# A change to a kernel

A Trainium2 kernel in raw Bass. Each change is traced through the code before it is run; then its result is given, and at the end why.

## The kernel

This version passes the check below. Parts that the changes do not touch are left out, as marked.

~~~python
import concourse.bass as bass
from concourse import mybir
from contextlib import ExitStack
B, S, D = 32, 128, 128
R = 16
E = 8
SHARED = 2
GB = 4
N = GB * S
GROUPS = B // GB
PAD = S + 1
EPS = 1e-8
KEEP = 0.8
BIG = 3.0e38
SU = SHARED * 2
WF, WI, WH = 0, 1, 2
W1, W3 = 3, 3 + SU
WR = 3 + 2 * SU
WL = WR + E
BLOCKS = WL + 1
class Step:
    def __init__(self, start, register=None, step=2):
        self.start, self.register, self.step = start, register, step
    def plus(self, n):
        return Step(self.start + n, self.register, self.step)
    @property
    def runs(self):
        return self.register is not None or 0 <= self.start < GROUPS
    @property
    def first(self):
        return self.register is None and self.start == 0
    @property
    def parity(self):
        return self.start % 2
    def count(self, per_group, k):
        if self.register is None:
            return self.start * per_group + k
        return self.register * (self.step * per_group) + (self.start * per_group + k)
def build(nc, xT, condT, fsT, fsR, itok, wfT, bf, wiT, bi, whT, bh, wrT, rbias, s1T, s3T, s2T, r1T, r2T, wlT, fcb,
          c_block, c_sel, c_eye, c_index, c_rank, outT):
    F32, F32R, I32 = mybir.dt.float32, mybir.dt.float32r, mybir.dt.int32
    ALU, ACT, AX = mybir.AluOpType, mybir.ActivationFunctionType, mybir.AxisListType
    with ExitStack() as ctx:
        def sb(name, shape, dt=F32):
            return ctx.enter_context(nc.sbuf_tensor(name, shape, dt))
        def sem(name):
            return ctx.enter_context(nc.semaphore(name))
        w_raw = sb("w_raw", [128, BLOCKS, 128])
        w_hi = sb("w_hi", [128, BLOCKS, 128], F32R)
        w_lo = sb("w_lo", [128, BLOCKS, 128], F32R)
        down = sb("down", [128, SU + E, 128])
        wr_raw = sb("wr_raw", [128, 2, E])
        wr_hi = sb("wr_hi", [128, E], F32R)
        wr_lo = sb("wr_lo", [128, E], F32R)
        cond = sb("cond", [128, B])
        biases = sb("biases", [128, 4])
        route_bias = sb("route_bias", [128, E])
        rank = sb("rank", [128, E])
        index = sb("index", [128, 2])
        block_mask = sb("block_mask", [128, N])
        sel_raw = sb("sel_raw", [128, E, 128])
        sel = sb("sel", [128, E, 128], F32R)
        eye_raw = sb("eye_raw", [128, 128])
        eye = sb("eye", [128, 128], F32R)
        eps_col = sb("eps_col", [128, 1])
        ones = sb("ones", [128, 128])
        scan_mask = sb("scan_mask", [128, GB * PAD])
        tok_i = sb("tok_i", [128, B], I32)
        tok_f = sb("tok_f", [128, B])
        keep = sb("keep", [128, B])
# ... lines 71 to 74 left out
        bias2 = sb("bias2", [128, B])
# ... lines 76 to 124 left out
        bank = [ctx.enter_context(nc.psum_tensor(f"bank{i}", [128, N], F32)) for i in range(8)]
        ACC, ROUTE, LOWRANK, LINEAR = bank[5], bank[6], bank[7], bank[4]
        GATE = (bank[3], bank[7])
        PAIRS = ((bank[3], bank[4]), (bank[7], bank[5]), (bank[0], bank[1]), (bank[2], bank[3]))
        w0_loaded, wup_loaded, down_loaded = sem("w0_loaded"), sem("wup_loaded"), sem("down_loaded")
        small_loaded, consts_loaded = sem("small_loaded"), sem("consts_loaded")
        x_loaded, x_res_loaded = sem("x_loaded"), sem("x_res_loaded")
        v_loaded, u_loaded, out_stored = sem("v_loaded"), sem("u_loaded"), sem("out_stored")
        w0_split, wup_split, consts_ready = sem("w0_split"), sem("wup_split"), sem("consts_ready")
        pads_ready, keep_ready, kept_counted = sem("pads_ready"), sem("keep_ready"), sem("kept_counted")
        setup_step, cond_routed, route_cond_ready = sem("setup_step"), sem("cond_routed"), sem("route_cond_ready")
# ... lines 136 to 146 left out
        shared_mm, silu_ready, h_shared_ready = sem("shared_mm"), sem("silu_ready"), sem("h_shared_ready")
        expert_mm, gate_mm, gelu_ready = sem("expert_mm"), sem("gate_mm"), sem("gelu_ready")
        h_gated_ready, down_mm = sem("h_gated_ready"), sem("down_mm")
        x2_ready, x2_hi_ready, x2_lo_ready = sem("x2_ready"), sem("x2_hi_ready"), sem("x2_lo_ready")
        v_hi_ready, v_lo_ready = sem("v_hi_ready"), sem("v_lo_ready")
        z1_mm, z1_ready, linear_mm, act2_ready = sem("z1_mm"), sem("z1_ready"), sem("linear_mm"), sem("act2_ready")
        x3_ready, out_ready = sem("x3_ready"), sem("out_ready")
        block = ctx.enter_context(nc.Block())
        GATE_STEPS = 24
        SETUP_STEPS = 11
        SMALL = 10
        TURNS = (GROUPS - 4) // 2
        def columns(g, width):
            return bass.ds(g.count(width, 0), width)
        def column(g, per_group, j):
            return bass.ds(g.count(per_group, j), 1)
        @block.sync
        def _(sp):
            def step(g):
                if g.plus(3).runs:
                    sp.wait_ge(x_lo_ready, g.plus(2).count(1, 1))
                    sp.dma_start(x_in[:], xT[:, columns(g.plus(3), N)]).then_inc(x_loaded, 16)
                if g.plus(2).runs:
                    sp.wait_ge(x1_ready, g.plus(1).count(1, 1))
                    sp.dma_start(x_res[:], xT[:, columns(g.plus(2), N)]).then_inc(x_res_loaded, 16)
                if not g.first:
                    sp.wait_ge(out_ready, g.count(1, 0))
                    sp.dma_start(v_in[:], fsT[:, columns(g, GB * R)]).then_inc(v_loaded, 16)
                    for half in range(2):
                        sp.dma_start(u_in[64 * half:64 * half + 64, :],
                                     fsR[columns(g, GB * R), :]).then_inc(u_loaded, 16)
                    sp.dma_start(outT[:, columns(g.plus(-1), N)], out_sb[:]).then_inc(out_stored, 16)
            sp.dma_start(x_in[:], xT[:, 0:N]).then_inc(x_loaded, 16)
            for n, w in enumerate((wfT, wiT, whT)):
                sp.dma_start(w_raw[:, n, :], w).then_inc(w0_loaded, 16)
            sp.dma_start(x_res[:], xT[:, 0:N]).then_inc(x_res_loaded, 16)
            sp.dma_start(w_raw[:, W1:W3, :], s1T).then_inc(wup_loaded, 16)
            sp.dma_start(w_raw[:, W3:WR, :], s3T).then_inc(wup_loaded, 16)
            sp.dma_start(w_raw[:, WR:WL, :], r1T).then_inc(wup_loaded, 16)
            sp.dma_start(w_raw[:, WL, :], wlT).then_inc(wup_loaded, 16)
            sp.dma_start(v_in[:], fsT[:, 0:GB * R]).then_inc(v_loaded, 16)
            for half in range(2):
                sp.dma_start(u_in[64 * half:64 * half + 64, :], fsR[0:GB * R, :]).then_inc(u_loaded, 16)
            sp.dma_start(down[:, 0:SU, :], s2T).then_inc(down_loaded, 16)
            sp.dma_start(down[:, SU:SU + E, :], r2T).then_inc(down_loaded, 16)
            sp.wait_ge(x_lo_ready, 1)
            sp.dma_start(x_in[:], xT[:, N:2 * N]).then_inc(x_loaded, 16)
            sp.wait_ge(x1_ready, 1)
            sp.dma_start(x_res[:], xT[:, N:2 * N]).then_inc(x_res_loaded, 16)
            sp.wait_ge(x_lo_ready, 2)
            sp.dma_start(x_in[:], xT[:, 2 * N:3 * N]).then_inc(x_loaded, 16)
            step(Step(0))
            with sp.Fori(0, TURNS) as turn:
                step(Step(1, turn))
                step(Step(2, turn))
            step(Step(GROUPS - 3))
            step(Step(GROUPS - 2))
            step(Step(GROUPS - 1))
            sp.wait_ge(out_ready, GROUPS)
            sp.dma_start(outT[:, (GROUPS - 1) * N:GROUPS * N], out_sb[:]).then_inc(out_stored, 16)
            sp.wait_ge(out_stored, 16 * (GROUPS + 1))
        @block.scalar
        def _(act):
            act.dma_start(biases[:, 0:1], bf).then_inc(small_loaded, 16)
            act.dma_start(biases[:, 1:2], bi).then_inc(small_loaded, 16)
            act.dma_start(biases[:, 2:3], bh).then_inc(small_loaded, 16)
            act.dma_start(cond[:], condT).then_inc(small_loaded, 16)
            act.dma_start(wr_raw[:], wrT).then_inc(small_loaded, 16)
            act.dma_start(route_bias[:], rbias.partition_broadcast(128)).then_inc(small_loaded, 16)
            act.dma_start(biases[:, 3:4], fcb).then_inc(small_loaded, 16)
            act.dma_start(tok_i[:], itok.partition_broadcast(128)).then_inc(small_loaded, 16)
            act.dma_start(index[:], c_index).then_inc(small_loaded, 16)
            act.dma_start(rank[:], c_rank).then_inc(small_loaded, 16)
            act.dma_start(eye_raw[:], c_eye).then_inc(consts_loaded, 16)
            act.dma_start(sel_raw[:], c_sel).then_inc(consts_loaded, 16)
            act.dma_start(block_mask[:], c_block).then_inc(consts_loaded, 16)
            def gates(g):
                if g.first:
                    act.wait_ge(small_loaded, 16 * SMALL)
                act.wait_ge(gates_mm, g.count(3, 1))
                nc.scalar.activation(forget[:], bank[0][:], ACT.Sigmoid, bias=biases[:, 0:1]).then_inc(forget_ready, 1)
                act.wait_ge(gates_mm, g.count(3, 2))
                if not g.first:
                    act.wait_ge(input_norm_ready, g.count(1, 0))
                nc.scalar.activation(inp[:], bank[1][:], ACT.Sigmoid, bias=biases[:, 1:2]).then_inc(inp_ready, 1)
                act.wait_ge(gates_mm, g.count(3, 3))
                if not g.first:
                    act.wait_ge(new_info_ready, g.count(1, 0))
                nc.scalar.activation(cand[:], bank[2][:], ACT.Identity, bias=biases[:, 2:3]).then_inc(cand_ready, 1)
            def logs(g, before):
                nc.scalar.preload_act_table_set("natural_log_exp_and_others")
                if g.runs:
                    act.wait_ge(gate_sum_ready, g.count(1, 1))
                    nc.scalar.activation(log_sum[:], gate_sum[:], ACT.Ln).then_inc(log_sum_ready, 1)
                    act.wait_ge(log_sum_ready, g.count(1, 1))
                    nc.scalar.activation(inv_sum[:], log_sum[:], ACT.Exp, scale=-1.0).then_inc(inv_sum_ready, 1)
                if before.runs:
                    act.wait_ge(log_scale_ready, before.count(1, 1))
                    nc.scalar.activation(scaling[:], log_scale[:], ACT.Exp).then_inc(scaling_ready, 1)
                    nc.scalar.activation(retained[:].rearrange("p (b s) -> p b s", b=GB),
                                         log_cum[:].rearrange("p (b s) -> p b s", b=GB)[:, :, 1:PAD],
                                         ACT.Exp).then_inc(retained_ready, 1)
                if g.runs:
                    act.wait_ge(forget_norm_ready, g.count(1, 1))
                    if g.first:
                        act.wait_ge(pads_ready, 4)
                    nc.scalar.activation(log_ret[:].rearrange("p (b s) -> p b s", b=GB)[:, :, 1:PAD],
                                         forget_norm[:].rearrange("p (b s) -> p b s", b=GB),
                                         ACT.Ln, bias=eps_col[:, 0:1]).then_inc(log_ret_ready, 1)
            def scores(g):
                nc.scalar.preload_act_table_set("sigmoid_and_others")
                act.wait_ge(logits_ready, g.count(1, 1))
                nc.scalar.activation(score[:], logits[:], ACT.Sigmoid).then_inc(score_ready, 1)
            def shared(g):
                nc.scalar.preload_act_table_set("silu_and_others")
                for s in range(SU):
                    act.wait_ge(shared_mm, g.count(SU, s + 1))
                    if s >= 2 or not g.first:
                        act.wait_ge(h_shared_ready, g.count(SU, s - 1))
                    nc.scalar.activation(silu[s % 2][:], PAIRS[s][0][:], ACT.Silu).then_inc(silu_ready, 1)
            def experts(g, prev):
                for e in range(E):
                    if e == 3:
                        linear(prev)
                    act.wait_ge(expert_mm, g.count(E, e + 1))
                    if e >= 3:
                        act.wait_ge(h_gated_ready, g.count(E, e - 2))
                    elif e == 0 and not g.first:
                        act.wait_ge(h_gated_ready, g.count(E, 0))
                    nc.scalar.activation(gelu[e % 3][:], bank[e % 3][:], ACT.Gelu).then_inc(gelu_ready, 1)
            def linear(g):
                if g.runs:
                    if g.first:
                        act.wait_ge(setup_step, SETUP_STEPS)
                    act.wait_ge(linear_mm, g.count(1, 1))
                    if not g.first:
                        act.wait_ge(x3_ready, g.count(1, 0))
                    for j in range(GB):
                        last = nc.scalar.activation(act2[:, j * S:(j + 1) * S], LINEAR[:, j * S:(j + 1) * S], ACT.Gelu,
                                                    bias=bias2[:, column(g, GB, j)])
                    last.then_inc(act2_ready, 1)
            def step(g):
                scores(g)
                if g.plus(2).runs:
                    gates(g.plus(2))
                shared(g)
                if g.plus(1).runs:
                    logs(g.plus(2), g.plus(1))
                nc.scalar.preload_act_table_set("gelu_and_others")
                experts(g, g.plus(-1))
            nc.scalar.preload_act_table_set("sigmoid_and_others")
            gates(Step(0))
            logs(Step(0), Step(-1))
            logs(Step(-1), Step(0))
            nc.scalar.preload_act_table_set("sigmoid_and_others")
            gates(Step(1))
            logs(Step(1), Step(-1))
# ... lines 304 to 312 left out
        def _(pool):
            nc.gpsimd.memset(ones[:], 1.0).then_inc(consts_ready, 1)
            nc.gpsimd.memset(out_sb[:], 0.0).then_inc(out_stored, 16)
            def split_x(g):
                pool.wait_ge(x_hi_ready, g.count(1, 1))
                nc.gpsimd.tensor_tensor(x_lo[:], x_in[:], x_hi[:].bitcast(F32), ALU.subtract)\
                    .then_inc(x_lo_ready, 1)
            def input_norms(g):
                pool.wait_ge(inv_sum_ready, g.count(1, 1))
                pool.wait_ge(inp_ready, g.count(1, 1))
                nc.gpsimd.tensor_tensor(input_norm[:], inp[:], inv_sum[:], ALU.mult).then_inc(input_norm_ready, 1)
            def new_infos(g):
                pool.wait_ge(input_norm_ready, g.count(1, 1))
                pool.wait_ge(cand_ready, g.count(1, 1))
                if not g.first:
                    pool.wait_ge(scaled_ready, g.count(1, 0))
                nc.gpsimd.tensor_tensor(new_info[:], input_norm[:], cand[:], ALU.mult).then_inc(new_info_ready, 1)
            def scale(g):
                pool.wait_ge(scaling_ready, g.count(1, 1))
                pool.wait_ge(new_info_ready, g.count(1, 1))
                if g.first:
                    pool.wait_ge(pads_ready, 4)
                nc.gpsimd.tensor_tensor(scaled[:].rearrange("p (b s) -> p b s", b=GB)[:, :, 1:PAD],
                                        scaling[:].rearrange("p (b s) -> p b s", b=GB),
                                        new_info[:].rearrange("p (b s) -> p b s", b=GB), ALU.mult)\
                    .then_inc(scaled_ready, 1)
            def residual1(g):
                pool.wait_ge(hidden_ready, g.count(1, 1))
                pool.wait_ge(x_res_loaded, g.count(16, 16))
                nc.gpsimd.tensor_tensor(x1[g.parity][:], hidden[:], x_res[:], ALU.add).then_inc(x1_ready, 1)
                pool.wait_ge(x1_hi_ready, g.count(1, 1))
                nc.gpsimd.tensor_tensor(x1_lo[g.parity][:], x1[g.parity][:], x1_hi[g.parity][:].bitcast(F32),
                                        ALU.subtract).then_inc(x1_lo_ready, 1)
            def output(g):
                if g.runs:
                    pool.wait_ge(act2_ready, g.count(1, 1))
                    pool.wait_ge(x2_ready, g.count(1, 1))
                    nc.gpsimd.tensor_tensor(x3[:], x2[:], act2[:], ALU.add).then_inc(x3_ready, 1)
                    pool.wait_ge(x3_ready, g.count(1, 1))
                    pool.wait_ge(out_stored, g.count(16, 16))
                    if g.first:
                        pool.wait_ge(setup_step, SETUP_STEPS)
                    nc.gpsimd.tensor_tensor(out_sb[:].rearrange("p (b s) -> p b s", b=GB),
                                            x3[:].rearrange("p (b s) -> p b s", b=GB),
                                            gain[:, columns(g, GB)].unsqueeze(2).to_broadcast([128, GB, S]),
                                            ALU.mult).then_inc(out_ready, 1)
            def step(g):
                nxt, after_next = g.plus(1), g.plus(2)
                if after_next.runs:
                    input_norms(after_next)
                if nxt.runs:
                    scale(nxt)
                if after_next.runs:
                    new_infos(after_next)
                if nxt.runs:
                    residual1(nxt)
                if g.plus(3).runs:
                    split_x(g.plus(3))
                if not g.first:
                    output(g.plus(-1))
            split_x(Step(0))
            input_norms(Step(0))
            new_infos(Step(0))
            scale(Step(0))
            split_x(Step(1))
            residual1(Step(0))
            input_norms(Step(1))
            new_infos(Step(1))
            split_x(Step(2))
            step(Step(0))
            with pool.Fori(0, TURNS) as turn:
                step(Step(1, turn))
                step(Step(2, turn))
            step(Step(GROUPS - 3))
            step(Step(GROUPS - 2))
# ... lines 388 to 390 left out
        def _(dve):
            def split_x(g):
                dve.wait_ge(x_loaded, g.count(16, 16))
                if not g.first:
                    dve.wait_ge(gates_mm, g.plus(-1).count(3, 3))
                nc.vector.tensor_copy(x_hi[:], x_in[:]).then_inc(x_hi_ready, 1)
            def seq(t):
                return t[:].rearrange("p (b s) -> p b s", b=GB)
            def gate_total(g):
                dve.wait_ge(forget_ready, g.count(1, 1))
                dve.wait_ge(inp_ready, g.count(1, 1))
                nc.vector.scalar_tensor_tensor(gate_sum[:], forget[:], EPS, inp[:], ALU.add, ALU.add)\
                    .then_inc(gate_sum_ready, 1)
            def normalize(g):
                dve.wait_ge(inv_sum_ready, g.count(1, 1))
                nc.vector.tensor_tensor(forget_norm[:], forget[:], inv_sum[:], ALU.mult).then_inc(forget_norm_ready, 1)
            def retention(g):
                dve.wait_ge(log_ret_ready, g.count(1, 1))
                if g.first:
                    dve.wait_ge(pads_ready, 4)
                if not g.first:
                    dve.wait_ge(retained_ready, g.count(1, 0))
                nc.vector.tensor_tensor_scan(log_cum[:], scan_mask[:], log_ret[:], 0.0, ALU.mult, ALU.add)\
                    .then_inc(log_cum_ready, 1)
                dve.wait_ge(log_cum_ready, g.count(1, 1))
                nc.vector.tensor_tensor(seq(log_scale), seq(log_cum)[:, :, S:PAD].to_broadcast([128, GB, S]),
                                        seq(log_cum)[:, :, 0:S], ALU.subtract).then_inc(log_scale_ready, 1)
            def recurrence(g):
                dve.wait_ge(scaled_ready, g.count(1, 1))
                nc.vector.tensor_tensor_scan(scaled_cum[:], scan_mask[:], scaled[:], 0.0, ALU.mult, ALU.add)\
                    .then_inc(scaled_cum_ready, 1)
                dve.wait_ge(scaled_cum_ready, g.count(1, 1))
                dve.wait_ge(retained_ready, g.count(1, 1))
                if not g.first:
                    dve.wait_ge(x1_ready, g.count(1, 0))
                for j in range(GB):
                    last = nc.vector.scalar_tensor_tensor(
                        hidden[:, j * S:(j + 1) * S], retained[:, j * S:(j + 1) * S], cond[:, column(g, GB, j)],
                        scaled_cum[:, j * PAD + 1:(j + 1) * PAD], ALU.mult, ALU.add)
                last.then_inc(hidden_ready, 1)
            def split_x1(g):
                dve.wait_ge(x1_ready, g.count(1, 1))
                nc.vector.tensor_copy(x1_hi[g.parity][:], x1[g.parity][:]).then_inc(x1_hi_ready, 1)
            def route_logits(g):
                dve.wait_ge(route_mm, g.count(1, 1))
                if g.first:
                    dve.wait_ge(route_cond_ready, 1)
                nc.vector.tensor_tensor(logits[:], ROUTE[:, 0:GB * E], route_cond[:, columns(g, GB * E)], ALU.add)\
                    .then_inc(logits_ready, 1)
            tt = nc.vector.tensor_tensor
            sc = score[:].rearrange("p (b e) -> p b e", b=GB)
            def wide(t):
                return t[:].unsqueeze(2).to_broadcast([128, GB, E])
            def per_expert(t):
                return t[:].unsqueeze(1).to_broadcast([128, GB, E])
            def gate_link(g, done):
                def link(ins, wait=True):
                    nonlocal done
                    ins.then_inc(gate_step, 1)
                    if wait:
                        dve.wait_ge(gate_step, g.count(GATE_STEPS, done))
                    done += 1
                return link
# ... lines 454 to 466 left out
            def choose_second(g):
                link = gate_link(g, 7)
                link(nc.vector.scalar_tensor_tensor(t8["rest"][:], t8["one1"][:], -BIG, t8["biased"][:],
                                                    ALU.mult, ALU.add))
                choose(g, link, "2", "rest")
            def gates_of_chosen(g):
# ... lines 473 to 475 left out
                link(nc.vector.tensor_reduce(t1["denom"][:], t8["kept"][:], AX.X, ALU.add))
                link(nc.vector.tensor_scalar(t1["denom_eps"][:], t1["denom"][:], 1e-9, None, ALU.add), wait=False)
                link(nc.vector.tensor_scalar(t1["valid"][:], t1["denom"][:], 1e-9, None, ALU.is_gt))
                link(nc.vector.reciprocal(t1["inv_denom"][:], t1["denom_eps"][:]), wait=False)
                link(nc.vector.tensor_scalar(t1["fallback"][:], t1["valid"][:], -0.5, 0.5, ALU.mult, ALU.add))
                link(tt(t1["gain_valid"][:], t1["inv_denom"][:], t1["valid"][:], ALU.mult), wait=False)
                link(tt(t8["even"][:], t8["chosen"][:], wide(t1["fallback"]), ALU.mult))
                link(tt(t8["gate_a"][:], t8["kept"][:], wide(t1["gain_valid"]), ALU.mult))
# ... lines 484 to 487 left out
            def gates_out(g):
                dve.wait_ge(gates_T_mm, g.count(1, 1))
                if not g.first:
                    dve.wait_ge(gate_mm, g.plus(-1).count(E, E))
                nc.vector.tensor_copy(gates_T[:], ROUTE[:]).then_inc(gates_T_ready, 1)
            def shared(g, s):
                dve.wait_ge(silu_ready, g.count(SU, s + 1))
                if s == 0 and not g.first:
                    dve.wait_ge(down_mm, g.plus(-1).count(E, E))
                nc.vector.scalar_tensor_tensor(h_shared[:, s, :], silu[s % 2][:], 1.0 / SHARED,
                                               PAIRS[s][1][:], ALU.mult, ALU.mult)\
                    .then_inc(h_shared_ready, 1)
            def expert(g, e):
                dve.wait_ge(gelu_ready, g.count(E, e + 1))
# ... lines 502 to 506 left out
            def residual2(g):
                dve.wait_ge(down_mm, g.count(E, E))
                if not g.first:
                    dve.wait_ge(x3_ready, g.count(1, 0))
                nc.vector.scalar_tensor_tensor(x2[:], ACC[:], 1.0 / 4, x1[g.parity][:], ALU.mult, ALU.add)\
                    .then_inc(x2_ready, 1)
                dve.wait_ge(x2_ready, g.count(1, 1))
                nc.vector.tensor_copy(x2_hi[:], x2[:]).then_inc(x2_hi_ready, 1)
                dve.wait_ge(x2_hi_ready, g.count(1, 1))
                nc.vector.tensor_tensor(x2_lo[:], x2[:], x2_hi[:].bitcast(F32), ALU.subtract).then_inc(x2_lo_ready, 1)
            def split_v(g):
                dve.wait_ge(v_loaded, g.count(16, 16))
# ... lines 519 to 524 left out
            def mask_z1(g):
                if g.runs:
                    dve.wait_ge(z1_mm, g.count(1, 1))
                    nc.vector.tensor_tensor(z1[:], block_mask[:], LOWRANK[:], ALU.mult).then_inc(z1_ready, 1)
            setup = [0]
            def link(ins):
                setup[0] += 1
                ins.then_inc(setup_step, 1)
                dve.wait_ge(setup_step, setup[0])
            nc.vector.memset(eps_col[:], EPS).then_inc(pads_ready, 1)
            nc.vector.memset(log_ret[:], 0.0).then_inc(pads_ready, 1)
            nc.vector.memset(scaled[:], 0.0).then_inc(pads_ready, 1)
            link(nc.vector.memset(scan_mask[:], 1.0))
            nc.vector.memset(seq(scan_mask)[:, :, 0:1], 0.0).then_inc(pads_ready, 1)
            dve.wait_ge(w0_loaded, 48)
            nc.vector.tensor_copy(w_hi[:, 0:W1, :], w_raw[:, 0:W1, :]).then_inc(w0_split, 1)
            split_x(Step(0))
            dve.wait_ge(w0_split, 1)
            nc.vector.tensor_tensor(w_lo[:, 0:W1, :], w_raw[:, 0:W1, :], w_hi[:, 0:W1, :].bitcast(F32), ALU.subtract)\
                .then_inc(w0_split, 1)
            dve.wait_ge(small_loaded, 16 * SMALL)
            nc.vector.tensor_scalar(keep[:], cond[:], KEEP, None, ALU.is_lt).then_inc(keep_ready, 1)
            link(nc.vector.tensor_copy(tok_f[:], tok_i[:]))
            link(nc.vector.tensor_scalar(hit_a[:], tok_f[:], index[:, 0:1], None, ALU.is_equal))
            link(nc.vector.tensor_scalar(hit_b[:], tok_f[:], index[:, 1:2], None, ALU.is_equal))
            link(nc.vector.tensor_tensor(hit_a[:], hit_a[:], hit_b[:], ALU.add))
            link(nc.vector.tensor_scalar(bias2[:], cond[:], biases[:, 3:4], None, ALU.add))
            link(nc.vector.tensor_copy(wr_hi[:], wr_raw[:, 0, :]))
            link(nc.vector.tensor_tensor(wr_lo[:], wr_raw[:, 0, :], wr_hi[:].bitcast(F32), ALU.subtract))
            gate_total(Step(0))
            normalize(Step(0))
            retention(Step(0))
            dve.wait_ge(wup_loaded, 64)
            for a, b in ((W1, WR), (WR, BLOCKS)):
                nc.vector.tensor_copy(w_hi[:, a:b, :], w_raw[:, a:b, :]).then_inc(wup_split, 1)
                dve.wait_ge(wup_split, 1 if a == W1 else 3)
                nc.vector.tensor_tensor(w_lo[:, a:b, :], w_raw[:, a:b, :], w_hi[:, a:b, :].bitcast(F32), ALU.subtract)\
                    .then_inc(wup_split, 1)
                if a == W1:
                    recurrence(Step(0))
                    split_x(Step(1))
                    split_x1(Step(0))
            dve.wait_ge(kept_counted, 1)
            link(nc.vector.tensor_scalar(all_zero[:], bank[6][:, 0:B], 0.0, None, ALU.is_equal))
            link(nc.vector.tensor_tensor(hit_b[:], all_zero[:], hit_a[:], ALU.mult))
            dve.wait_ge(cond_routed, 1)
            nc.vector.tensor_copy(route_cond[:], bank[7][:, 0:B * E]).then_inc(route_cond_ready, 1)
            nc.vector.tensor_tensor(gain[:], hit_b[:], keep[:], ALU.max).then_inc(keep_ready, 1)
            dve.wait_ge(keep_ready, 2)
            dve.wait_ge(route_cond_ready, 1)
            link(nc.vector.tensor_scalar(gain[:], gain[:], 1.0, None, ALU.add))
            assert setup[0] == SETUP_STEPS
            dve.wait_ge(consts_loaded, 48)
            dve.wait_ge(consts_ready, 1)
            nc.vector.tensor_copy(eye[:], eye_raw[:]).then_inc(consts_ready, 1)
            nc.vector.tensor_copy(sel[:], sel_raw[:]).then_inc(consts_ready, 1)
            nc.vector.memset(gate_parts[:].bitcast(F32), 0.0).then_inc(consts_ready, 1)
            dve.wait_ge(consts_ready, 4)
            gate_total(Step(1))
            normalize(Step(1))
            retention(Step(1))
            split_x(Step(2))
            route_logits(Step(0))
            def step(g):
                nxt, after_next, prev = g.plus(1), g.plus(2), g.plus(-1)
                choose_first(g)
                if not g.first:
                    split_v(prev)
                if after_next.runs:
                    gate_total(after_next)
                choose_second(g)
                shared(g, 0)
                shared(g, 1)
                shared(g, 2)
                shared(g, 3)
                gates_of_chosen(g)
                if after_next.runs:
                    normalize(after_next)
                if not g.first:
                    mask_z1(prev)
                gates_out(g)
                if after_next.runs:
                    retention(after_next)
                for e in range(E):
                    expert(g, e)
                    if e == 1 and nxt.runs:
                        recurrence(nxt)
                    if e == 3 and nxt.runs:
                        split_x1(nxt)
                    if e == 4 and g.plus(3).runs:
                        split_x(g.plus(3))
                if nxt.runs:
                    route_logits(nxt)
                residual2(g)
# ... lines 619 to 628 left out
        def _(pe):
            def split_product(out, w, hi, lo, start=True, stop=True):
                nc.tensor.matmul(out, w_hi[:, w, :], hi, start=start, stop=False)
                nc.tensor.matmul(out, w_lo[:, w, :], hi, start=False, stop=False)
                return nc.tensor.matmul(out, w_hi[:, w, :], lo, start=False, stop=stop)
            def gates(g):
                if g.first:
                    pe.wait_ge(w0_split, 2)
                elif g.start <= 2:
                    pe.wait_ge(cand_ready, g.start)
                else:
                    pe.wait_ge(gelu_ready, g.plus(-3).count(E, E))
                pe.wait_ge(x_hi_ready, g.count(1, 1))
                pe.wait_ge(x_lo_ready, g.count(1, 1))
                for n in (WF, WI, WH):
                    split_product(bank[n][:], n, x_hi[:], x_lo[:]).then_inc(gates_mm, 1)
            def route(g):
                pe.wait_ge(x1_hi_ready, g.count(1, 1))
                pe.wait_ge(x1_lo_ready, g.count(1, 1))
                if g.first:
                    pe.wait_ge(route_cond_ready, 1)
                else:
                    pe.wait_ge(gates_T_ready, g.count(1, 0))
                for j in range(GB):
                    out = ROUTE[:, j * E:(j + 1) * E]
                    hi, lo = (t[g.parity][:, j * S:(j + 1) * S] for t in (x1_hi, x1_lo))
                    nc.tensor.matmul(out, hi, wr_hi[:], start=True, stop=False)
                    nc.tensor.matmul(out, hi, wr_lo[:], start=False, stop=False)
                    last = nc.tensor.matmul(out, lo, wr_hi[:], start=False, stop=True)
                last.then_inc(route_mm, 1)
            def shared(g):
                if g.first:
                    pe.wait_ge(wup_split, 4)
                for s in range(SU):
                    if s == 0 and not g.first:
                        pe.wait_ge(h_gated_ready, g.count(E, 0))
                    elif s == 1 and not g.first:
                        pe.wait_ge(x2_ready, g.count(1, 0))
                    elif s == 2:
                        if g.plus(2).runs:
# ... lines 669 to 671 left out
                    elif s == 3:
                        pe.wait_ge(silu_ready, g.count(SU, 1))
                    hi, lo = x1_hi[g.parity][:], x1_lo[g.parity][:]
                    split_product(PAIRS[s][0][:], W1 + s, hi, lo)
                    split_product(PAIRS[s][1][:], W3 + s, hi, lo).then_inc(shared_mm, 1)
            def transpose_gates(g):
                pe.wait_ge(gate_parts_ready, g.count(1, 1))
                if g.first:
                    pe.wait_ge(consts_ready, 4)
                for j in range(GB):
                    last = nc.tensor.matmul(ROUTE[:, j * S:(j + 1) * S], gate_parts[:, j, :], eye[:],
                                            start=True, stop=True)
                last.then_inc(gates_T_mm, 1)
            def low_rank(g):
                if g.runs:
                    pe.wait_ge(x2_lo_ready, g.count(1, 1))
                    pe.wait_ge(v_lo_ready, g.count(1, 1))
                    if g.plus(1).runs:
                        pe.wait_ge(silu_ready, g.plus(1).count(SU, 2))
                    v = v_parts[:].rearrange("p h k -> p (h k)")
                    nc.tensor.matmul(LOWRANK[:], v, x2_hi[:], start=True, stop=False)
                    nc.tensor.matmul(LOWRANK[:], v, x2_lo[:], start=False, stop=True).then_inc(z1_mm, 1)
            def linear(g):
                if g.runs:
                    if g.plus(1).runs:
                        pe.wait_ge(h_shared_ready, g.plus(1).count(SU, 1))
                    split_product(LINEAR[:], WL, x2_hi[:], x2_lo[:], stop=False)
                    pe.wait_ge(z1_ready, g.count(1, 1))
                    pe.wait_ge(u_loaded, g.count(32, 32))
                    nc.tensor.matmul(LINEAR[:], u_in[:], z1[:], start=False, stop=True).then_inc(linear_mm, 1)
            def up(g, e):
                if e < 3:
                    if e == 0:
                        pe.wait_ge(h_shared_ready, g.count(SU, SU))
                else:
                    pe.wait_ge(gelu_ready, g.count(E, e - 2))
                split_product(bank[e % 3][:], WR + e, x1_hi[g.parity][:], x1_lo[g.parity][:]).then_inc(expert_mm, 1)
            def spread_gate(g, e):
                if e == 0:
                    pe.wait_ge(gates_T_ready, g.count(1, 1))
                if e == 1 and not g.first:
                    pe.wait_ge(z1_ready, g.count(1, 0))
                if e >= 2:
                    pe.wait_ge(h_gated_ready, g.count(E, e - 1))
                nc.tensor.matmul(GATE[e % 2][:], sel[:, e, :], gates_T[:], start=True, stop=True).then_inc(gate_mm, 1)
            def shared_down(g):
                if g.first:
                    pe.wait_ge(down_loaded, 32)
                else:
                    pe.wait_ge(x2_ready, g.count(1, 0))
                pe.wait_ge(h_shared_ready, g.count(SU, SU))
                for s in range(SU):
                    nc.tensor.matmul(ACC[:], down[:, s, :], h_shared[:, s, :], start=(s == 0), stop=False)
            def expert_down(g, e):
                pe.wait_ge(h_gated_ready, g.count(E, e + 1))
                nc.tensor.matmul(ACC[:], down[:, SU + e, :], h_gated[e % 3][:], start=False, stop=(e == E - 1))\
                    .then_inc(down_mm, 1)
            def step(g):
                prev = g.plus(-1)
                if g.plus(2).runs:
                    gates(g.plus(2))
                shared(g)
                if not g.first:
                    low_rank(prev)
                shared_down(g)
                if not g.first:
                    linear(prev)
                up(g, 0)
                transpose_gates(g)
                up(g, 1)
                spread_gate(g, 0)
                for e in range(E):
                    if e + 2 < E:
                        up(g, e + 2)
                    if e + 1 < E:
                        spread_gate(g, e + 1)
                    elif g.plus(1).runs:
                        route(g.plus(1))
                    expert_down(g, e)
            gates(Step(0))
            pe.wait_ge(keep_ready, 1)
            pe.wait_ge(consts_ready, 1)
            nc.tensor.matmul(bank[6][:, 0:B], ones[:], keep[:], start=True, stop=True).then_inc(kept_counted, 1)
            for b in range(B):
                last = nc.tensor.matmul(bank[7][:, b * E:(b + 1) * E], cond[:, b:b + 1].to_broadcast([128, 128]),
                                        wr_raw[:, 1, :], start=True, stop=True)
            last.then_inc(cond_routed, 1)
            gates(Step(1))
            route(Step(0))
            step(Step(0))
            with pe.Fori(0, TURNS) as turn:
                step(Step(1, turn))
                step(Step(2, turn))
# ... lines 765 to 769 left out
_OUT = (D, B * S)
def kernel(x, cond_1024, fside_Bx1x1024x16_0, itok_B_14_1018, L0_cond_W_f, L0_cond_b_f, L0_cond_W_i, L0_cond_b_i,
# ... lines 772 to 775 left out
    from concourse.bass_utils import run_bass_kernel_spmd
    def lay(a, *axes):
        a = np.asarray(a)
        return np.ascontiguousarray(a.transpose(*axes) if axes else a)
# ... lines 780 to 784 left out
    block_mask = np.where(sequence[:, None] == np.arange(N)[None, :] // S, f(1.0 / (D * R)), f(0)).astype(f)
    sel = np.zeros((128, E, 128), f)
    for e in range(E):
        sel[e, e, :] = 1
        sel[E + e, e, :] = 1
    arrays = {
        "xT": lay(np.asarray(x).reshape(B * S, D), 1, 0),
        "condT": lay(cond_1024, 1, 0),
        "fsT": lay(fside[:, 0], 1, 0, 2).reshape(D, B * R),
        "fsR": lay(fside[:, 0], 0, 2, 1).reshape(B * R, D),
        "itok": lay(itok_B_14_1018),
        "wfT": lay(L0_cond_W_f, 1, 0), "bf": lay(L0_cond_b_f).reshape(D, 1),
        "wiT": lay(L0_cond_W_i, 1, 0), "bi": lay(L0_cond_b_i).reshape(D, 1),
        "whT": lay(L0_cond_W_h, 1, 0), "bh": lay(L0_cond_b_h).reshape(D, 1),
        "wrT": lay(np.asarray(L1_cond_W_router).reshape(E, 2, D), 2, 1, 0),
        "rbias": lay(L1_cond_router_bias),
        "s1T": lay(s_w1.reshape(SU, 128, D), 2, 0, 1),
        "s3T": lay(s_w3.reshape(SU, 128, D), 2, 0, 1),
        "s2T": lay(s_w2.reshape(SHARED, D, 2, 128), 3, 0, 2, 1).reshape(128, SU, D),
        "r1T": lay(L1_cond_r_w1, 2, 0, 1),
        "r2T": lay(L1_cond_r_w2, 2, 0, 1),
        "wlT": lay(L2_cond_W, 1, 0), "fcb": lay(L2_cond_fc_bias).reshape(D, 1),
        "c_block": block_mask,
        "c_sel": sel,
        "c_eye": np.eye(128, dtype=f),
        "c_index": np.stack([k, k - D], 1).astype(f),
        "c_rank": np.ascontiguousarray(np.broadcast_to((E - np.arange(E)).astype(f), (128, E))),
    }
    nc = bacc.Bacc("TRN2", target_bir_lowering=False, num_devices=1)
    args = [nc.dram_tensor(f"in_{n}", a.shape, mybir.dt.from_np(a.dtype), kind="ExternalInput").ap()
            for n, a in arrays.items()]
    out = nc.dram_tensor("out_T", _OUT, mybir.dt.float32, kind="ExternalOutput").ap()
    build(nc, *args, out)
    r = run_bass_kernel_spmd(nc, [{f"in_{n}": a for n, a in arrays.items()}], core_ids=[0])
    outT = r.results[0]["out_T"]
    return np.ascontiguousarray(np.asarray(outT).reshape(D, B, S).transpose(1, 2, 0))
~~~

## The check

Each version is built for the chip and then run in the instruction-level simulator with its race detector on. The run must end, and the outputs must be finite and agree with the reference within bounds. A version can fail by a data race, a semaphore race, a deadlock, NaN or inf, wrong values, a read of memory that it has not written, or a refusal by the build. The simulator fills memory that was never written with NaN and refuses most reads of bytes that still belong to an earlier tile. The race detector takes semaphore waits and drains, with what follows from them, as order. Queue order serves between TensorE's matmuls and transposes, except in the row-tile case below; on another engine it does not order a compute instruction's write after an earlier compute instruction's read, whatever the distance. It also counts as data races, when nothing orders them, two engines on one PSUM bank and 32-partition quadrant, reads included; two matmuls from different row tiles of one tiling mode into one bank and quadrant; and two Pool instructions in which different Q7 cores both read or both write the same 16 partitions, the cores being counted from each operand's start partition. A wait on an engine's compute instruction covers its earlier compute instructions. Most reads of SBUF or PSUM bytes last written under another tensor's name are refused, padding included.

## Change 1, to the kernel above

~~~diff
--- before.py
+++ after.py
@@ -36,8 +36,9 @@
         if self.register is None:
             return self.start * per_group + k
         return self.register * (self.step * per_group) + (self.start * per_group + k)
-def build(nc, xT, condT, fsT, fsR, itok, wfT, bf, wiT, bi, whT, bh, wrT, rbias, s1T, s3T, s2T, r1T, r2T, wlT, fcb,
-          c_block, c_sel, c_eye, c_index, c_rank, outT):
+COND, BIASES, ROUTER, ROUTE_BIAS, INDEX, RANK = 0, B, B + 4, B + 4 + 2 * E, B + 4 + 3 * E, B + 6 + 3 * E
+SMALL = RANK + E
+def build(nc, xT, small_in, fsT, fsR, itok, gatesT, s1T, s3T, s2T, r1T, r2T, wlT, c_block, c_sel, c_eye, outT):
     F32, F32R, I32 = mybir.dt.float32, mybir.dt.float32r, mybir.dt.int32
     ALU, ACT, AX = mybir.AluOpType, mybir.ActivationFunctionType, mybir.AxisListType
     with ExitStack() as ctx:
@@ -49,14 +50,16 @@
         w_hi = sb("w_hi", [128, BLOCKS, 128], F32R)
         w_lo = sb("w_lo", [128, BLOCKS, 128], F32R)
         down = sb("down", [128, SU + E, 128])
-        wr_raw = sb("wr_raw", [128, 2, E])
+        small = sb("small", [128, SMALL])
+        wr_raw = small[:, ROUTER:ROUTER + 2 * E].rearrange("p (h e) -> p h e", h=2)
         wr_hi = sb("wr_hi", [128, E], F32R)
         wr_lo = sb("wr_lo", [128, E], F32R)
-        cond = sb("cond", [128, B])
-        biases = sb("biases", [128, 4])
-        route_bias = sb("route_bias", [128, E])
-        rank = sb("rank", [128, E])
-        index = sb("index", [128, 2])
+        cond = small[:, COND:COND + B]
+        biases = small[:, BIASES:BIASES + 4]
+        route_bias = small[:, ROUTE_BIAS:ROUTE_BIAS + E]
+        rank = small[:, RANK:RANK + E]
+        index = small[:, INDEX:INDEX + 2]
+        cond_weight = sb("cond_weight", [128, B, E])
         block_mask = sb("block_mask", [128, N])
         sel_raw = sb("sel_raw", [128, E, 128])
         sel = sb("sel", [128, E, 128], F32R)
@@ -154,7 +157,6 @@
         block = ctx.enter_context(nc.Block())
         GATE_STEPS = 24
         SETUP_STEPS = 11
-        SMALL = 10
         TURNS = (GROUPS - 4) // 2
         def columns(g, width):
             return bass.ds(g.count(width, 0), width)
@@ -177,8 +179,7 @@
                                      fsR[columns(g, GB * R), :]).then_inc(u_loaded, 16)
                     sp.dma_start(outT[:, columns(g.plus(-1), N)], out_sb[:]).then_inc(out_stored, 16)
             sp.dma_start(x_in[:], xT[:, 0:N]).then_inc(x_loaded, 16)
-            for n, w in enumerate((wfT, wiT, whT)):
-                sp.dma_start(w_raw[:, n, :], w).then_inc(w0_loaded, 16)
+            sp.dma_start(w_raw[:, 0:W1, :], gatesT).then_inc(w0_loaded, 16)
             sp.dma_start(x_res[:], xT[:, 0:N]).then_inc(x_res_loaded, 16)
             sp.dma_start(w_raw[:, W1:W3, :], s1T).then_inc(wup_loaded, 16)
             sp.dma_start(w_raw[:, W3:WR, :], s3T).then_inc(wup_loaded, 16)
@@ -207,22 +208,15 @@
             sp.wait_ge(out_stored, 16 * (GROUPS + 1))
         @block.scalar
         def _(act):
-            act.dma_start(biases[:, 0:1], bf).then_inc(small_loaded, 16)
-            act.dma_start(biases[:, 1:2], bi).then_inc(small_loaded, 16)
-            act.dma_start(biases[:, 2:3], bh).then_inc(small_loaded, 16)
-            act.dma_start(cond[:], condT).then_inc(small_loaded, 16)
-            act.dma_start(wr_raw[:], wrT).then_inc(small_loaded, 16)
-            act.dma_start(route_bias[:], rbias.partition_broadcast(128)).then_inc(small_loaded, 16)
-            act.dma_start(biases[:, 3:4], fcb).then_inc(small_loaded, 16)
+            nc.scalar.preload_act_table_set("sigmoid_and_others")
+            act.dma_start(small[:], small_in).then_inc(small_loaded, 16)
             act.dma_start(tok_i[:], itok.partition_broadcast(128)).then_inc(small_loaded, 16)
-            act.dma_start(index[:], c_index).then_inc(small_loaded, 16)
-            act.dma_start(rank[:], c_rank).then_inc(small_loaded, 16)
             act.dma_start(eye_raw[:], c_eye).then_inc(consts_loaded, 16)
             act.dma_start(sel_raw[:], c_sel).then_inc(consts_loaded, 16)
             act.dma_start(block_mask[:], c_block).then_inc(consts_loaded, 16)
             def gates(g):
                 if g.first:
-                    act.wait_ge(small_loaded, 16 * SMALL)
+                    act.wait_ge(small_loaded, 32)
                 act.wait_ge(gates_mm, g.count(3, 1))
                 nc.scalar.activation(forget[:], bank[0][:], ACT.Sigmoid, bias=biases[:, 0:1]).then_inc(forget_ready, 1)
                 act.wait_ge(gates_mm, g.count(3, 2))
@@ -294,7 +288,6 @@
                     logs(g.plus(2), g.plus(1))
                 nc.scalar.preload_act_table_set("gelu_and_others")
                 experts(g, g.plus(-1))
-            nc.scalar.preload_act_table_set("sigmoid_and_others")
             gates(Step(0))
             logs(Step(0), Step(-1))
             logs(Step(-1), Step(0))
@@ -371,14 +364,14 @@
                 if not g.first:
                     output(g.plus(-1))
             split_x(Step(0))
+            split_x(Step(1))
             input_norms(Step(0))
             new_infos(Step(0))
             scale(Step(0))
-            split_x(Step(1))
             residual1(Step(0))
+            split_x(Step(2))
             input_norms(Step(1))
             new_infos(Step(1))
-            split_x(Step(2))
             step(Step(0))
             with pool.Fori(0, TURNS) as turn:
                 step(Step(1, turn))
@@ -442,7 +435,7 @@
             def wide(t):
                 return t[:].unsqueeze(2).to_broadcast([128, GB, E])
             def per_expert(t):
-                return t[:].unsqueeze(1).to_broadcast([128, GB, E])
+                return t.unsqueeze(1).to_broadcast([128, GB, E])
             def gate_link(g, done):
                 def link(ins, wait=True):
                     nonlocal done
@@ -536,41 +529,46 @@
             nc.vector.memset(scaled[:], 0.0).then_inc(pads_ready, 1)
             link(nc.vector.memset(scan_mask[:], 1.0))
             nc.vector.memset(seq(scan_mask)[:, :, 0:1], 0.0).then_inc(pads_ready, 1)
-            dve.wait_ge(w0_loaded, 48)
+            dve.wait_ge(w0_loaded, 16)
             nc.vector.tensor_copy(w_hi[:, 0:W1, :], w_raw[:, 0:W1, :]).then_inc(w0_split, 1)
             split_x(Step(0))
             dve.wait_ge(w0_split, 1)
             nc.vector.tensor_tensor(w_lo[:, 0:W1, :], w_raw[:, 0:W1, :], w_hi[:, 0:W1, :].bitcast(F32), ALU.subtract)\
                 .then_inc(w0_split, 1)
-            dve.wait_ge(small_loaded, 16 * SMALL)
-            nc.vector.tensor_scalar(keep[:], cond[:], KEEP, None, ALU.is_lt).then_inc(keep_ready, 1)
+            dve.wait_ge(small_loaded, 32)
+            nc.vector.tensor_tensor(cond_weight[:], cond.unsqueeze(2).to_broadcast([128, B, E]),
+                                    wr_raw[:, 1, :].unsqueeze(1).to_broadcast([128, B, E]), ALU.mult)\
+                .then_inc(keep_ready, 1)
+            nc.vector.tensor_scalar(keep[:], cond, KEEP, None, ALU.is_lt).then_inc(keep_ready, 1)
             link(nc.vector.tensor_copy(tok_f[:], tok_i[:]))
             link(nc.vector.tensor_scalar(hit_a[:], tok_f[:], index[:, 0:1], None, ALU.is_equal))
             link(nc.vector.tensor_scalar(hit_b[:], tok_f[:], index[:, 1:2], None, ALU.is_equal))
             link(nc.vector.tensor_tensor(hit_a[:], hit_a[:], hit_b[:], ALU.add))
-            link(nc.vector.tensor_scalar(bias2[:], cond[:], biases[:, 3:4], None, ALU.add))
+            link(nc.vector.tensor_scalar(bias2[:], cond, biases[:, 3:4], None, ALU.add))
             link(nc.vector.tensor_copy(wr_hi[:], wr_raw[:, 0, :]))
             link(nc.vector.tensor_tensor(wr_lo[:], wr_raw[:, 0, :], wr_hi[:].bitcast(F32), ALU.subtract))
+            def split_up_weights(a, b, done):
+                nc.vector.tensor_copy(w_hi[:, a:b, :], w_raw[:, a:b, :]).then_inc(wup_split, 1)
+                dve.wait_ge(wup_split, done + 1)
+                nc.vector.tensor_tensor(w_lo[:, a:b, :], w_raw[:, a:b, :], w_hi[:, a:b, :].bitcast(F32), ALU.subtract)\
+                    .then_inc(wup_split, 1)
+            split_x(Step(1))
             gate_total(Step(0))
             normalize(Step(0))
             retention(Step(0))
             dve.wait_ge(wup_loaded, 64)
-            for a, b in ((W1, WR), (WR, BLOCKS)):
-                nc.vector.tensor_copy(w_hi[:, a:b, :], w_raw[:, a:b, :]).then_inc(wup_split, 1)
-                dve.wait_ge(wup_split, 1 if a == W1 else 3)
-                nc.vector.tensor_tensor(w_lo[:, a:b, :], w_raw[:, a:b, :], w_hi[:, a:b, :].bitcast(F32), ALU.subtract)\
-                    .then_inc(wup_split, 1)
-                if a == W1:
-                    recurrence(Step(0))
-                    split_x(Step(1))
-                    split_x1(Step(0))
+            split_up_weights(W1, WR, 0)
+            recurrence(Step(0))
+            split_x1(Step(0))
+            split_x(Step(2))
+            split_up_weights(WR, BLOCKS, 2)
             dve.wait_ge(kept_counted, 1)
             link(nc.vector.tensor_scalar(all_zero[:], bank[6][:, 0:B], 0.0, None, ALU.is_equal))
             link(nc.vector.tensor_tensor(hit_b[:], all_zero[:], hit_a[:], ALU.mult))
             dve.wait_ge(cond_routed, 1)
             nc.vector.tensor_copy(route_cond[:], bank[7][:, 0:B * E]).then_inc(route_cond_ready, 1)
             nc.vector.tensor_tensor(gain[:], hit_b[:], keep[:], ALU.max).then_inc(keep_ready, 1)
-            dve.wait_ge(keep_ready, 2)
+            dve.wait_ge(keep_ready, 3)
             dve.wait_ge(route_cond_ready, 1)
             link(nc.vector.tensor_scalar(gain[:], gain[:], 1.0, None, ALU.add))
             assert setup[0] == SETUP_STEPS
@@ -583,7 +581,6 @@
             gate_total(Step(1))
             normalize(Step(1))
             retention(Step(1))
-            split_x(Step(2))
             route_logits(Step(0))
             def step(g):
                 nxt, after_next, prev = g.plus(1), g.plus(2), g.plus(-1)
@@ -717,10 +714,8 @@
             def shared_down(g):
                 if g.first:
                     pe.wait_ge(down_loaded, 32)
-                else:
-                    pe.wait_ge(x2_ready, g.count(1, 0))
-                pe.wait_ge(h_shared_ready, g.count(SU, SU))
                 for s in range(SU):
+                    pe.wait_ge(h_shared_ready, g.count(SU, max(s + 1, 2)))
                     nc.tensor.matmul(ACC[:], down[:, s, :], h_shared[:, s, :], start=(s == 0), stop=False)
             def expert_down(g, e):
                 pe.wait_ge(h_gated_ready, g.count(E, e + 1))
@@ -734,10 +729,10 @@
                 if not g.first:
                     low_rank(prev)
                 shared_down(g)
+                transpose_gates(g)
                 if not g.first:
                     linear(prev)
                 up(g, 0)
-                transpose_gates(g)
                 up(g, 1)
                 spread_gate(g, 0)
                 for e in range(E):
@@ -749,13 +744,11 @@
                         route(g.plus(1))
                     expert_down(g, e)
             gates(Step(0))
-            pe.wait_ge(keep_ready, 1)
+            pe.wait_ge(keep_ready, 2)
             pe.wait_ge(consts_ready, 1)
             nc.tensor.matmul(bank[6][:, 0:B], ones[:], keep[:], start=True, stop=True).then_inc(kept_counted, 1)
-            for b in range(B):
-                last = nc.tensor.matmul(bank[7][:, b * E:(b + 1) * E], cond[:, b:b + 1].to_broadcast([128, 128]),
-                                        wr_raw[:, 1, :], start=True, stop=True)
-            last.then_inc(cond_routed, 1)
+            nc.tensor.matmul(bank[7][:, 0:B * E], ones[:], cond_weight[:].rearrange("p b e -> p (b e)"),
+                             start=True, stop=True).then_inc(cond_routed, 1)
             gates(Step(1))
             route(Step(0))
             step(Step(0))
@@ -789,26 +782,26 @@
         sel[E + e, e, :] = 1
     arrays = {
         "xT": lay(np.asarray(x).reshape(B * S, D), 1, 0),
-        "condT": lay(cond_1024, 1, 0),
+        "small": np.concatenate([
+            lay(cond_1024, 1, 0),
+            np.stack([np.asarray(a) for a in (L0_cond_b_f, L0_cond_b_i, L0_cond_b_h, L2_cond_fc_bias)], 1),
+            lay(np.asarray(L1_cond_W_router).reshape(E, 2, D), 2, 1, 0).reshape(D, 2 * E),
+            np.broadcast_to(np.asarray(L1_cond_router_bias), (128, E)),
+            np.stack([k, k - D], 1).astype(f),
+            np.broadcast_to((E - np.arange(E)).astype(f), (128, E))], 1),
         "fsT": lay(fside[:, 0], 1, 0, 2).reshape(D, B * R),
         "fsR": lay(fside[:, 0], 0, 2, 1).reshape(B * R, D),
         "itok": lay(itok_B_14_1018),
-        "wfT": lay(L0_cond_W_f, 1, 0), "bf": lay(L0_cond_b_f).reshape(D, 1),
-        "wiT": lay(L0_cond_W_i, 1, 0), "bi": lay(L0_cond_b_i).reshape(D, 1),
-        "whT": lay(L0_cond_W_h, 1, 0), "bh": lay(L0_cond_b_h).reshape(D, 1),
-        "wrT": lay(np.asarray(L1_cond_W_router).reshape(E, 2, D), 2, 1, 0),
-        "rbias": lay(L1_cond_router_bias),
+        "gatesT": lay(np.stack([np.asarray(a) for a in (L0_cond_W_f, L0_cond_W_i, L0_cond_W_h)]), 2, 0, 1),
         "s1T": lay(s_w1.reshape(SU, 128, D), 2, 0, 1),
         "s3T": lay(s_w3.reshape(SU, 128, D), 2, 0, 1),
         "s2T": lay(s_w2.reshape(SHARED, D, 2, 128), 3, 0, 2, 1).reshape(128, SU, D),
         "r1T": lay(L1_cond_r_w1, 2, 0, 1),
         "r2T": lay(L1_cond_r_w2, 2, 0, 1),
-        "wlT": lay(L2_cond_W, 1, 0), "fcb": lay(L2_cond_fc_bias).reshape(D, 1),
+        "wlT": lay(L2_cond_W, 1, 0),
         "c_block": block_mask,
         "c_sel": sel,
         "c_eye": np.eye(128, dtype=f),
-        "c_index": np.stack([k, k - D], 1).astype(f),
-        "c_rank": np.ascontiguousarray(np.broadcast_to((E - np.arange(E)).astype(f), (128, E))),
     }
     nc = bacc.Bacc("TRN2", target_bir_lowering=False, num_devices=1)
     args = [nc.dram_tensor(f"in_{n}", a.shape, mybir.dt.from_np(a.dtype), kind="ExternalInput").ap()
~~~

### Trace

1. Hunks in order.
   - `build` signature and `COND … RANK` column constants; global `SMALL`.
   - Buffer `small` [128, SMALL] replaces `wr_raw`, `cond`, `biases`, `route_bias`, `rank`, `index`, which become views; new `cond_weight` [128, 32, 8]; local `SMALL = 10` removed.
   - SP: one gate-weight DMA into `w_raw[:, 0:W1, :]`.
   - ACT: table preload moved up, DMAs merged, wait 32.
   - Pool: `split_x(Step(1))` and `split_x(Step(2))` earlier.
   - `per_expert` drops `[:]`.
   - DVE setup: waits 16 and 32, `cond_weight` product, `split_up_weights`, earlier `split_x(1)` and `split_x(2)`, `keep_ready` 3.
   - PE: `shared_down` waits changed, `transpose_gates` earlier, one matmul for `cond_routed`, `keep_ready` 2.
   - Host arrays packed.

2. Does the packed layout match? Columns: cond 0..32, biases 32..36, router 36..52, route_bias 52..60, index 60..62, rank 62..70, so `SMALL` is 70. The host concatenates 32 + 4 + 16 + 8 + 2 + 8 = 70 in that order. Biases stack as f, i, h, fc, matching columns 0, 1, 2, 3. The router is transposed to (D, 2, E) and flattened, matching `"p (h e) -> p h e"`. The bias arrays must be one-dimensional for `np.stack(..., 1)`; the old `.reshape(D, 1)` fits that, and the lines that could say otherwise are left out.

3. Argument order: the dict runs xT, small, fsT, fsR, itok, gatesT, s1T, s3T, s2T, r1T, r2T, wlT, c_block, c_sel, c_eye, then out. The signature is the same. `gatesT` is stack (3, out, in) transposed by (2, 0, 1) to (in, 3, out), which equals the three old `W.T` blocks side by side.

4. Are the load counts right? `small_loaded` receives two DMAs of 16, and both waits ask for 32, the full sum, so a partial count cannot satisfy them. `w0_loaded` receives one 16. Every view of `small` is written by the single DMA under that name. DVE and ACT both wait 32 before first use. `cond[:, column(...)]` slices a view at offset 0, as the dynamic slices of `xT` do. `choose` lines are left out; `per_expert` now needs a view, and `route_bias` and `rank` are views.

5. Is the one-matmul route sound? Old: for each b, `cond[:, b]` broadcast as stationary times `wr_raw[:, 1, :]`, so each output row is sum over k of cond[k,b]·wr[k,e]. New: `ones` transposed times `cond_weight[k, b, e] = cond[k,b]·wr[k,e]`, the same sum. The 256 fp32 columns take 1 KiB of bank 7, within the 512-column limit. Both product inputs start at partition 0, so the quadrant hazard does not arise. `cond_weight` adds 1 KiB per partition; the printed buffers are far from the limit.

6. `keep_ready`: DVE increments for `cond_weight` (1), `keep` (2), `gain` (3). PE waits 2 before the bank 6 matmul, and the bank 7 matmul follows on the same queue. Could the third increment satisfy the 2 early? No: `gain` follows `dve.wait_ge(kept_counted, 1)`, which follows PE's wait. DVE waits 3 before the in-place `gain` add. `ones` is covered by `consts_ready` 1, whose later increments come from DVE after its own wait for 1.

7. Does the earlier `split_x(1)` overwrite something live? DVE waits `x_loaded` 32 and `gates_mm` 3. The second x DMA follows `x_lo_ready` 1, so Pool has read `x_in` and the old `x_hi`. `gates_mm` 3 means PE has read `x_hi` and `x_lo`. Pool's write of `x_lo` waits `x_hi_ready` 2 and inherits both.

8. Does `split_x(2)` deadlock? DVE needs `x_loaded` 48 and `gates_mm` 6. SP issues that DMA after `x1_ready` 1 and `x_lo_ready` 2. `x1_ready` 1 comes from Pool `residual1(0)`, fed by `recurrence(0)`, which DVE issues before. `x_lo_ready` 2 comes from Pool's second item, before `input_norms(0)`. `gates_mm` 6 comes from PE `gates(1)`, which needs `keep_ready` 2, `consts_ready` 1, `cand_ready` 1, `x_hi_ready` 2, `x_lo_ready` 2: all are produced without a DVE line after `split_x(2)`. Pool issues `split_x(2)` after `residual1(0)`, whose `x1_hi_ready` wait is met by `split_x1(0)` before DVE's `split_x(2)`. No cycle.

9. Pool's `split_x(1)` ahead of `input_norms(0)`: it needs `x_hi_ready` 2, and DVE issues `split_x(1)` before `gate_total(0)`. ACT's `gates(1)` waits `input_norm_ready` 1 and `new_info_ready` 1, later in Pool's order and independent of ACT's `gates(1)`. Closed.

10. `split_up_weights`: counts 1, wait 1, 2, then 3, wait 3, 4. PE `shared` waits 4 on its first trip. The DVE setup links still number one for `scan_mask`, seven in the small block and three after, 11 = `SETUP_STEPS`.

11. ACT table: the `sigmoid_and_others` preload now precedes the DMAs; only DMAs and definitions lie before `gates(0)`, so the set is still active.

12. `shared_down` loses its `x2_ready` wait. Does anything else order `residual2(prev)`'s read of bank 5 before the new write? `shared(g)` at s == 1 has `pe.wait_ge(x2_ready, g.count(1, 0))`, earlier on the PE queue. Bank 5 is also `PAIRS[1][1]`, read by DVE for s = 1. The first wait is `max(1, 2)` = 2, so that read is done before `start=True`; then 2, 3, 4 guard each `h_shared[:, s, :]`. Concurrent DVE reads are of banks 1 and 3, and ACT reads banks 0 and 2; no shared bank.

13. `transpose_gates` now precedes `linear(prev)`. It waits `gate_parts_ready` for g, set around `gates_of_chosen` (partly left out), after DVE's four `shared` calls; those need `silu_ready` from ACT, fed by `shared_mm`, all issued earlier by PE. `linear`'s `z1_ready` comes later from `mask_z1(prev)`, which needs `z1_mm`, issued before the transpose, and from `normalize(after_next)`, which needs ACT's `logs`, none of which waits on the transpose. No cycle.

14. Bank 6 under the transpose: `route_logits(g)` read it before `gate_parts_ready` on DVE. `gates_out` waits `gates_T_mm` while PE works in banks 4, 0 and 1; `mask_z1` reads bank 7 and `spread_gate` 1 waits `z1_ready`. `x2_hi`, `x2_lo` are rewritten only after `down_mm` of g, behind `linear` on PE.

15. No fault is left. The riskiest new access is the early write of bank 5 in `shared_down`, closed by `max(s + 1, 2)` together with the `x2_ready` wait in `shared`. The forecast is a pass, with the remaining doubt in bias shapes and left-out lines.

Verdict before the run: it passes the check (chance of passing: 88 in 100).

### Result

The version passed the check.

## Why change 1 passed

A near version failed with a data race:

~~~text
PsumBankConflict: PSUM bank conflict (core 0): PE WRITE(bank5) and the earlier DVE READ(bank5) both use PSUM bank 5, partitions 0-31, and nothing orders them: the earlier instruction is DVE instruction #61 and engine PE is only synchronized with DVE instructions through #60.
[cut]
~~~

From that version to this one:

~~~diff
--- before.py
+++ after.py
@@ -716,5 +716,5 @@
                     pe.wait_ge(down_loaded, 32)
                 for s in range(SU):
-                    pe.wait_ge(h_shared_ready, g.count(SU, s + 1))
+                    pe.wait_ge(h_shared_ready, g.count(SU, max(s + 1, 2)))
                     nc.tensor.matmul(ACC[:], down[:, s, :], h_shared[:, s, :], start=(s == 0), stop=False)
             def expert_down(g, e):
~~~

The easiest place to break is bank 5. `ACC` is `bank[5]`, and `PAIRS[1]` is `(bank[7], bank[5])`, so DVE's `shared(g, 1)` reads bank 5 through `PAIRS[s][1][:]`. `shared_down` starts writing the same bank with `start=(s == 0)`.

Before the change, `pe.wait_ge(h_shared_ready, g.count(SU, SU))` held all four matmuls until DVE had done all four products. The change replaces it with a wait inside the loop, `g.count(SU, max(s + 1, 2))`. The per-group waits are 2, 2, 3, 4, so the first write already follows the s = 1 read.

The near version used `s + 1`, so its first matmul waited for 1 only: `h_shared` slice 0 was ready, but the bank 5 read was not ordered. Its message names a PE write and a DVE read of bank 5, with PE synchronized through #60 and the reader #61. Likely #60 is `shared(g, 0)` and #61 is `shared(g, 1)`; the message does not name the code lines.

The message decides the rule: nothing ordered two engines on one bank and quadrant. The PSUM page of the Trainium skill says that two such accesses at the same time raise a hardware error.

The removed `x2_ready` wait still stands in PE's `shared` at `s == 1`, earlier on the same queue.

The trace in hindsight. The forecast was right. Step 12 decided it: it found that `PAIRS[1][1]` is bank 5, that the first wait is `max(1, 2)` = 2, and that the `x2_ready` wait survives in `shared`. The recounted numbers hold: 70 columns in `small`, 1 KiB for `cond_weight`, 11 setup links, and `keep_ready` at 1, 2, 3.



Step 2 left the one-dimensional bias shapes open, and the pass settles that. Steps 4 and 13 touched on `choose` and `gates_of_chosen`, which are left out or partly left out; the pass shows no fault there in the simulator. No run on the chip is shown.

To carry over. When one full-count wait before a PSUM accumulation is split into per-step waits, check which earlier reads of the accumulator's bank it also ordered, not only the operand slice each matmul consumes. The first write needs the count that covers the last such read.
